# A change to a kernel

A Trainium2 kernel in raw Bass. Each change is traced through the code before it is run; then its result is given, and at the end why.

## The inputs

From the reference program:

~~~python
kernel_name = 'mk_conv_preact_d4_conv_nhwc256_r4_08f536'
~~~

The reference program's inputs, by name, type and shape:

~~~text
x: float32 [8, 16, 16, 64]
L0_conv_weight: float32 [144, 16, 16]
L0_conv_bias: float32 [16, 16]
L0_conv_gamma: float32 [16]
L0_conv_beta: float32 [16]
L0_conv_alpha: float32 [1]
L1_conv_Wq: float32 [64, 64]
L1_conv_Wk: float32 [64, 64]
L1_conv_Wv: float32 [64, 64]
L1_conv_w_lr: float32 [64]
L1_conv_w_forget: float32 [64]
L1_conv_w_eta: float32 [64]
L1_conv_w1_0: float32 [64, 128]
L1_conv_w2_0: float32 [128, 64]
L1_conv_w1_1: float32 [64, 128]
L1_conv_w2_1: float32 [128, 64]
L2_conv_W_qkv: float32 [192, 64]
L3_conv_in_w: float32 [64, 192]
L3_conv_in_b: float32 [192]
L3_conv_out_w: float32 [64, 64]
L3_conv_out_b: float32 [64]
L3_conv_gamma: float32 [64]
L3_conv_beta: float32 [64]
~~~

## The kernel

This version passes the check below. Parts that the changes do not touch are left out, as marked.

~~~python
from contextlib import ExitStack
import numpy as np
import concourse.bass as bass
from concourse import mybir
F32 = mybir.dt.float32
BF16 = mybir.dt.bfloat16
ALU = mybir.AluOpType
ACT = mybir.ActivationFunctionType
AX_X = mybir.AxisListType.X
B, H, W, C = 8, 16, 16, 64
BH, J = 2, 4
HW = H * W
POS = J * HW
NT = 2 * POS
P = 128
E1 = 128
NS = H
TOK = B * W
NK = 9
PADW = H + 6
NHD = 8
BANK = 512
GEPS = 1e-5
GC = 0.044715
GS = float(np.sqrt(2.0 / np.pi))
FILL = (1, 1, 1, 2)
POOL_SET = {"inv512": 1, "xpad": 2, "zero": 3, "bd": 10, "kv": 12, "scan": 16}
GRAD_SCALE = 2.0 / (W * C)
MAX_LR = 0.1
CONST_COLS = {}
def _const_layout():
    at = 0
    for name, width in (("ident", P), ("pair_half", P), ("sum16", P), ("ones64", P), ("dup64", P), ("head_sel", BH * NHD),
# ... lines 34 to 40 left out
def _param_layout():
    at = 0
    for name, width in (("conv_bias", 2), ("conv_gamma", 2), ("conv_beta", 2), ("conv_alpha", 1), ("wk", P), ("wv", P),
                        ("wq", P), ("gates", 6), ("mats_e", 3 * C), ("w1_0", E1), ("attn_q", P),
                        ("attn_k", P), ("attn_v", P), ("scan_w", 3 * P), ("scan_b", 3), ("out_w", P), ("out_b", 1),
# ... lines 46 to 50 left out
def conv_attn_scan_kernel(nc, xs_d, band_d, const_d, param_d, out_d):
    ctx = ExitStack()
    with ctx:
# ... lines 54 to 56 left out
        def sem(name):
            if name not in sems:
                sems[name] = ctx.enter_context(nc.semaphore(name))
            return sems[name]
        ps = ctx.enter_context(nc.psum_tensor("ps", [P, 8, BANK], F32))
        psf = ps[:, :, :].rearrange("p b n -> p (b n)")
        const = sb("const_sb", [P, NCONST])
        param = sb("param_sb", [P, NPARAM])
        def cst(name, rows=P):
            a, b = CONST_COLS[name]
            return const[0:rows, a:b]
# ... lines 68 to 70 left out
        ident = cst("ident")
        def carve(arena):
            at = [0]
            def take(*dims):
                n = int(np.prod(dims))
# ... lines 76 to 85 left out
        conv_cols, mem_cols, att_cols = carve(arena_conv), carve(arena_mem), carve(arena_att)
# ... lines 87 to 100 left out
        xc = sb("xc", [P, POS])
# ... lines 102 to 108 left out
        qt = sb("qt", [P, POS])
# ... lines 110 to 114 left out
        vals = sb("vals", [6, J * NS])
        eta_e = sb("eta_e", [P, NS * 8])
        keep_e = sb("keep_e", [P, NS * 8])
        eta_d = sb("eta_d", [P, NS * J])
        keep_d = sb("keep_d", [P, NS * J])
        keep_now = sb("keep_now", [P, 12])
        lrn = sb("lrn", [P, NS])
        lrh = sb("lrh", [P, NS])
        we = mem_cols(3, 8 * C)
        w10 = mem_cols(J * E1)
        wd = mem_cols(3, J * E1)
        qe = mem_cols(3, 8 * C)
        q10 = mem_cols(J * E1)
# ... lines 128 to 142 left out
        k_inv = sb("k_inv", [P, 2 * J * BH])
        q_inv = sb("q_inv", [P, 2 * J * BH])
# ... lines 145 to 153 left out
        wme = sb("wme", [P, 3, C])
        wms = sb("wms", [P, 3, C])
        w11s = sb("w11s", [P, 2, C])
        w10s = sb("w10s", [P, E1])
        w10m = sb("w10m", [P, E1])
        w11m = sb("w11m", [P, E1])
        uf = sb("uf", [P, NT])
        hf = sb("hf", [P, POS])
        xh = sb("xh", [P, POS])
# ... lines 163 to 173 stand in the diff
        inp = mem_again(B * ROW)
        sw = mem_again(B * ROW)
        rw = att_again(B * ROW)
        lam_b = att_again(HW * (B + 1))
        inp_b = att_again(HW * (B + 1))
        fb = conv_again(HW * (B + 1))
        rb = sb("rb", [P, HW * (B + 1)])
        tot = conv_again(NT)
        xrow = mem_again(2, J, P)
        sig_i = vbd
        silu = ktok
        og = uf
# ... lines 186 to 188 left out
        ysq = qt
        yv = sb("yv", [P, 2 * B])
        xo = xh[:, :].rearrange("p (q j n) -> p q j n", q=2, j=J)
        NWC = 4
        def seq_w(buf, lo, hi):
            return buf[:, :].rearrange("p (b w s) -> p b s w", w=W, s=H + 1)[:, lo:hi, 1:H + 1, :]
        def seq_b(buf, n):
            return buf[:, :].rearrange("p (w h s) -> p s h w", w=W, h=H)[:, 1 + 2 * n:3 + 2 * n]
        def seqs_b(buf, wc):
            n = W // NWC * H * (B + 1)
            return buf[:, wc * n:(wc + 1) * n]
        def bhw(ap, n=B):
# ... lines 201 to 206 stand in the diff
            sp.dma_start(xs[:, :, :], xs_d).then_inc(sem("x_in"), 16)
            sp.dma_start(const[:, :], const_d).then_inc(sem("const_in"), 16)
            sp.dma_start(band[:, :], band_d).then_inc(sem("band_in"), 16)
            sp.dma_start(param[:, :], param_d).then_inc(sem("param_in"), 16)
            for q in range(2):
                sp.wait_ge(sem("xo_ready"), q + 1)
                sp.dma_start(out_d[:, q, :, :], xo[:, q, :, :]).then_inc(sem("out_done"), 16)
            sp.wait_ge(sem("out_done"), 32)
        @block.gpsimd
        def _(pool):
# ... lines 217 to 226 left out
            pool.memset(kpad[:, :, :, :], 0.0).then_inc(sem("pool_set"), 1)
            pool.memset(vpad[:, :, :, :], 0.0).then_inc(sem("pool_set"), 1)
            pool.wait_ge(sem("q_inv"), 1)
            pool.tensor_copy(hf[:, :].rearrange("p (n c) -> p n c", c=C),
                             q_inv[:, :].unsqueeze(2).broadcast_to([P, 2 * J * BH, C])).then_inc(sem("q_spread"), 1)
            pool.wait_ge(sem("const_in"), 16)
            pool.wait_ge(sem("coef_ready"), 1)
            with pool.Fori(0, NS) as t:
# ... lines 235 to 238 left out
                pool.tensor_tensor(spread_now[:, :], cst("block_j"), lrh[:, bass.ds(t, 1)].broadcast_to([P, J]),
# ... lines 240 to 242 left out
                pool.tensor_tensor(k_fbd[:, :].rearrange("p (j n) -> p j n", j=J),
                                   ktok[:, bass.ts(t, P)].unsqueeze(1).broadcast_to([P, J, P]),
                                   spread_now[:, :].unsqueeze(2).broadcast_to([P, J, P]), ALU.mult).then_inc(sem("k_fbd"), 1)
                def kept_part(m, new, done):
                    pool.wait_ge(sem(new), t + 1)
                    pool.tensor_tensor(qe[:, m, :].rearrange("p (b d) -> p b d", b=8),
                                       we[:, m, :].rearrange("p (b d) -> p b d", b=8),
                                       keep_now[:, 0:8].unsqueeze(2).broadcast_to([P, 8, C]),
                                       ALU.mult).then_inc(sem(done), 1)
                kept_part(1, "w11_new", "q_11")
                kept_part(2, "w21_new", "q_21")
# ... lines 254 to 256 left out
                kept_part(0, "w20_new", "q_20")
                pool.wait_ge(sem("w10_new"), t + 1)
                pool.tensor_tensor(q10[:, :].rearrange("p (j e) -> p j e", j=J), w10[:, :].rearrange("p (j e) -> p j e", j=J),
                                   keep_now[:, 8:12].unsqueeze(2).broadcast_to([P, J, E1]),
                                   ALU.mult).then_inc(sem("q_10"), 1)
                pool.wait_ge(sem("h1_tok"), t + 1)
# ... lines 263 to 277 stand in the diff
            act.activation(sq[:, :, :], xs[:, :, :], ACT.Square).then_inc(sem("sq0"), 1)
            act.wait_ge(sem("const_in"), 16)
            act.wait_ge(sem("gvar0"), 1)
            act.activation(gst[:, 3, :], gst[:, 2, :], ACT.Sqrt, bias=cst("eps")).then_inc(sem("gstd0"), 1)
            act.wait_ge(sem("cvar"), 1)
            act.activation(csm[:, 2, :], csm[:, 1, :], ACT.Sqrt, bias=cst("eps")).then_inc(sem("cstd"), 1)
            act.wait_ge(sem("caff"), 1)
            for m in range(2):
                act.activation(relu_p[:, m, :], ps[:, m, :], ACT.Relu, bias=csm[:, 5, m:m + 1], scale=csm[:, 4, m:m + 1])
                act.activation(relu_n[:, m, :], ps[:, m, :], ACT.Relu, bias=csm[:, 7, m:m + 1],
                               scale=csm[:, 6, m:m + 1]).then_inc(sem("relu"), 1)
            act.wait_ge(sem("x1_tp"), 1)
            act.activation(xc[:, :], psf[:, 2 * BANK:4 * BANK], ACT.Copy).then_inc(sem("x1_ready"), 1)
            act.wait_ge(sem("nvar"), 1)
            act.activation(nsm[:, 2, :], nsm[:, 1, :], ACT.Sqrt, bias=cst("eps")).then_inc(sem("nstd"), 1)
            act.preload_act_table_set("gelu_apprx_tanh_and_others")
            act.wait_ge(sem("gate_done"), 1)
            act.activation(gates[:, :], psf[0:6, 0:POS], ACT.Tanh, scale=0.5).then_inc(sem("gate_sig"), 1)
            act.wait_ge(sem("kq_done"), 1)
            act.activation(sq[:, :, :], ps[:, 2:4, :], ACT.Square).then_inc(sem("kq_sq"), 1)
            act.preload_act_table_set("sqrt_and_others")
            act.activation(kraw[:, :], psf[:, 2 * BANK:4 * BANK], ACT.Copy).then_inc(sem("kraw"), 1)
            act.wait_ge(sem("kq_sum"), 1)
            act.activation(k_inv[:, :], ps[:, 6, 0:2 * J * BH], ACT.Sqrt).then_inc(sem("kq_norm"), 1)
            act.wait_ge(sem("kq_done"), 2)
            act.activation(sq[:, :, :], ps[:, 4:6, :], ACT.Square).then_inc(sem("kq_sq"), 1)
            act.activation(qraw[:, :], psf[:, 4 * BANK:6 * BANK], ACT.Copy).then_inc(sem("qraw"), 1)
            act.wait_ge(sem("kq_sum"), 2)
            act.activation(q_inv[:, :], ps[:, 6, 2 * J * BH:4 * J * BH], ACT.Sqrt).then_inc(sem("kq_norm"), 1)
            act.preload_act_table_set("gelu_apprx_tanh_and_others")
            act.wait_ge(sem("pool_set"), POOL_SET["bd"] - 2)
            act.wait_ge(sem("v_done"), 1)
            for b2 in range(BH):
                act.activation(vbd[:, :].rearrange("p (t j g w) -> p g t j w", t=NS, j=J, g=BH)[64 * b2:64 * b2 + 64, b2],
                               psf[64 * b2:64 * b2 + 64, 4 * BANK:6 * BANK].rearrange("p (j t w) -> p t j w", j=J, t=NS),
                               ACT.Copy).then_inc(sem("v_ready"), 1)
            for half, bank in ((0, 6), (1, 4)):
                act.wait_ge(sem("ktok_tp"), half + 1)
                act.activation(ktok[:, half * POS:(half + 1) * POS], psf[:, bank * BANK:(bank + 2) * BANK], ACT.Copy)\
                   .then_inc(sem("ktok_ready"), 1)
            with act.Fori(0, NS) as t:
                def hidden(i, done, ready, kept):
                    act.wait_ge(sem(done), t + 1)
                    act.activation(act_u[:, i, :], ps[:, 4, P * i:P * i + P], ACT.Gelu_apprx_tanh).then_inc(sem(ready), 1)
                    act.activation(z_sq[:, i, :], ps[:, 4, P * i:P * i + P], ACT.Square)
                    act.activation(z_cp[:, i, :], ps[:, 4, P * i:P * i + P], ACT.Copy).then_inc(sem(kept), 1)
                def tanh(i, y, th):
                    act.wait_ge(sem(y), t + 1)
                    act.activation(z_t[:, i, :], z_y[:, i, :], ACT.Tanh, scale=GS * GC).then_inc(sem(th), 1)
# ... lines 327 to 329 left out
                def turned(m, bank, tp, cp):
                    act.wait_ge(sem(tp), t + 1)
                    act.activation(wd[:, m, :], ps[:, bank, :], ACT.Copy).then_inc(sem(cp), 1)
                def token_rows(out, bank, col, tp, done):
                    act.wait_ge(sem(tp), t + 1)
                    act.activation(out, ps[:, bank, col:col + P], ACT.Copy).then_inc(sem(done), 1)
# ... lines 336 to 343 left out
                token_rows(h1_tok[:, :], 7, 0, "h1_tp", "h1_tok")
                tanh(1, "y1", "tanh1")
                tanh_sq(1, "tanh1", "t2_1")
                token_rows(u_tok[:, 1, :], 7, P, "u1_tp", "u1_tok")
# ... lines 348 to 359 stand in the diff
            act.activation(aq[:, :], psf[:, 0:2 * BANK], ACT.Copy).then_inc(sem("aq_ready"), 1)
            act.wait_ge(sem("pool_set"), POOL_SET["kv"])
            act.wait_ge(sem("aqkv_done"), 3)
            act.activation(vpad[:, :, 3:3 + H, 3:3 + W], bhw(psf[:, 4 * BANK:6 * BANK], J), ACT.Copy).then_inc(sem("av_ready"), 1)
            act.wait_ge(sem("sub_ready"), 1)
            act.activation(att[:, :, :], att[:, :, :], ACT.Exp, scale=float((C // NHD) ** -0.5)).then_inc(sem("exp_done"), 1)
            act.wait_ge(sem("att_ready"), 1)
            for n in range(NK):
                if n >= 2:
                    act.wait_ge(sem("att_tp"), n - 1)
                act.activation(attx[n % 2][:, :].rearrange("p (h d) -> p h d", d=C // NHD),
# ... lines 371 to 376 stand in the diff
                act.activation(seq_w(lam, 2 * n, 2 * n + 2), bhw(ps[:, n, :], 2), ACT.Sigmoid, bias=par("scan_b")[:, 0:1])\
                   .then_inc(sem("lam_ready"), 1)
                act.activation(seq_b(lam_b, n), bhw(ps[:, n, :], 2), ACT.Sigmoid, bias=par("scan_b")[:, 0:1])\
                   .then_inc(sem("lam_b"), 1)
                act.wait_ge(sem("feat_done"), 2 * n + 2)
                act.activation(sig_i[:, n * BANK:(n + 1) * BANK], ps[:, 4 + n, :], ACT.Sigmoid, bias=par("scan_b")[:, 1:2])\
                   .then_inc(sem("sig_ready"), 1)
            for n in range(4):
                act.wait_ge(sem("feat_done"), 8 + n + 1)
                act.activation(og[:, n * BANK:(n + 1) * BANK], ps[:, n, :], ACT.Sigmoid, bias=par("scan_b")[:, 2:3])\
                   .then_inc(sem("og_ready"), 1)
                act.wait_ge(sem("inp_ready"), n + 1)
                act.activation(seq_b(inp_b, n), seq_w(inp, 2 * n, 2 * n + 2), ACT.Copy).then_inc(sem("inp_b"), 1)
            act.preload_act_table_set("sqrt_and_others")
# ... lines 391 to 395 left out
            act.activation(yv[:, :], yv[:, :], ACT.Sqrt, scale=1.0 / C, bias=cst("eps")).then_inc(sem("ystd"), 1)
        @block.vector
        def _(dve):
            linked = [0]
            def link(ins):
                linked[0] += 1
                ins.then_inc(sem("dve_link"), 1)
                dve.wait_ge(sem("dve_link"), linked[0])
            dve.wait_ge(sem("gsum0"), 1)
            dve.tensor_reduce(gst[:, 0, :], ps[:, 0, :].rearrange("p (g k) -> p g k", k=2), AX_X, ALU.add)
            link(dve.tensor_reduce(gst[:, 1, :], ps[:, 1, :].rearrange("p (g k) -> p g k", k=2), AX_X, ALU.add))
            link(dve.tensor_tensor(gst[:, 2, :], gst[:, 0, :], gst[:, 0, :], ALU.mult))
            dve.tensor_tensor(gst[:, 2, :], gst[:, 1, :], gst[:, 2, :], ALU.subtract).then_inc(sem("gvar0"), 1)
            dve.wait_ge(sem("gstd0"), 1)
            link(dve.reciprocal(gst[:, 3, :], gst[:, 3, :]))
            def group_cols(row):
                return gst[:, row, :].rearrange("p (b g) -> p b g", b=B).unsqueeze(3).broadcast_to([P, B, C // 2, 2])
            dve.wait_ge(sem("pool_set"), POOL_SET["xpad"])
            for q in range(2):
                inner = xpad[:, q, :, 1:C + 1].rearrange("p b (g k) -> p b g k", k=2)
                link(dve.tensor_tensor(inner, xs[:, q, :].rearrange("p (b g k) -> p b g k", b=B, k=2), group_cols(0), ALU.subtract))
                dve.tensor_tensor(inner, inner, group_cols(3), ALU.mult).then_inc(sem("xpad_ready"), 1)
            dve.wait_ge(sem("param_in"), 16)
            for m in range(2):
                dve.wait_ge(sem("conv_done"), m + 1)
                link(dve.bn_stats(cstat[:, m, :], ps[:, m, :]))
                link(dve.bn_aggr(cmv[:, m, :], cstat[:, m, :]))
            mean, var = cmv[:, :, 0], cmv[:, :, 1]
            link(dve.tensor_tensor(csum[:, 0, :], mean, par("conv_bias"), ALU.add))
            link(dve.tensor_tensor(csum[:, 1, :], csum[:, 0, :], csum[:, 0, :], ALU.mult))
            dve.tensor_tensor(csum[:, 1, :], csum[:, 1, :], var, ALU.add).then_inc(sem("csum"), 1)
# ... lines 427 to 443 left out
            def group_norm(n):
                for j in range(J):
                    dve.bn_stats(nst[:, j, :], xc[:, j * HW:(j + 1) * HW]).then_inc(sem("bn_part"), 1)
                dve.wait_ge(sem("bn_part"), J * (n + 1))
                for j in range(J):
                    last = dve.bn_aggr(nmv[:, j, :], nst[:, j, :])
# ... lines 450 to 452 left out
                dve.tensor_tensor(nsm[:, 7, :], nsm[:, 4, :], nmv[:, :, 1], ALU.add).then_inc(sem("npart"), 1)
# ... lines 454 to 464 left out
            for m, new, buf in ((0, "w20_new", we), (1, "w11_new", we), (2, "q_21", qe)):
                dve.tensor_copy(buf[:, m, :].rearrange("p (b d) -> p b d", b=8),
                                par("mats_e")[:, m * C:(m + 1) * C].unsqueeze(1).broadcast_to([P, 8, C])).then_inc(sem(new), 1)
            dve.tensor_copy(w10[:, :].rearrange("p (j e) -> p j e", j=J), par("w1_0").unsqueeze(1).broadcast_to([P, J, E1]))\
               .then_inc(sem("w10_new"), 1)
# ... lines 470 to 476 left out
            dve.tensor_copy(nrm[:, :].rearrange("p (n c) -> p n c", c=C),
                            k_inv[:, :].unsqueeze(2).broadcast_to([P, 2 * J * BH, C])).then_inc(sem("k_spread"), 1)
# ... lines 479 to 486 left out
            dve.tensor_scalar(lrh[:, :], ps[:, 7, 384:384 + NS], 0.5, None, ALU.mult).then_inc(sem("coef_ready"), 1)
# ... lines 488 to 490 left out
            for b2 in range(BH):
                s = slice(64 * b2, 64 * b2 + 64)
                last = dve.tensor_tensor(kbd[:, :].rearrange("p (t j g w) -> p g t j w", t=NS, j=J, g=BH)[s, b2],
                                         kraw[s, :].rearrange("p (j t w) -> p t j w", j=J, t=NS),
                                         psf[s, 0:2 * BANK].rearrange("p (j t w) -> p t j w", j=J, t=NS), ALU.mult)
            last.then_inc(sem("kbd_ready"), 1)
# ... lines 497 to 501 left out
            dve.tensor_tensor(qt[:, :], qraw[:, :], psf[:, 2 * BANK:4 * BANK], ALU.mult).then_inc(sem("qt_ready"), 1)
# ... lines 503 to 505 left out
            with dve.Fori(0, NS) as t:
# ... lines 507 to 519 left out
                def slope_1(i, t2):
                    dve.wait_ge(sem(t2), t + 1)
                    dve.scalar_tensor_tensor(z_s1[:, i, :], z_t2[:, i, :], -1.0, z_cp[:, i, :], ALU.add, ALU.mult).then_inc(sem("slope"), 1)
# ... lines 523 to 530 left out
                def by_pair(out, col, tp, done, scale):
                    dve.wait_ge(sem(tp), t + 1)
                    dve.scalar_tensor_tensor(out[:, :].rearrange("p (j n) -> p j n", j=J),
                                             ps[:, 7, col:col + P].unsqueeze(1).broadcast_to([P, J, P]), scale,
                                             cst("block_j").unsqueeze(2).broadcast_to([P, J, P]), ALU.mult, ALU.mult)\
                       .then_inc(sem(done), 1)
                def updated(m, grad, q, done):
                    dve.wait_ge(sem(grad), t + (1 if m < 3 else 2))
                    dve.wait_ge(sem(q), t + 1)
                    if m < 3:
                        dve.tensor_tensor(we[:, m, :], ps[:, m, :], qe[:, m, :], ALU.add).then_inc(sem(done), 1)
                    else:
                        dve.tensor_tensor(w10[:, :], ps[:, 3, :], q10[:, :], ALU.add).then_inc(sem(done), 1)
                mom_scale(1)
                updated(2, "g21", "q_21", "w21_new")
                dve.wait_ge(sem("h1_ps"), t + 1)
                for b2 in range(BH):
                    last = dve.tensor_tensor(halves(h1bd[:, :], b2), halves(ps[:, 5, 0:P], b2),
                                             halves(kbd[:, bass.ts(t, P)], b2), ALU.add)
                last.then_inc(sem("h1_ready"), 1)
# ... lines 551 to 559 left out
                for b2 in range(BH):
                    last = dve.tensor_tensor(halves(rbd[:, :], b2), halves(ps[:, 5, P:2 * P], b2), halves(h1mv[:, :], b2), ALU.add)
                last.then_inc(sem("r_ready"), 1)
# ... lines 563 to 567 left out
                dve.scalar_tensor_tensor(dz[:, 1, :], z_g[:, 1, :], 1.0, ps[:, 4, 2 * P:3 * P], ALU.add, ALU.mult).then_inc(sem("dz1_ready"), 1)
# ... lines 569 to 571 left out
                for b2 in range(BH):
                    last = dve.scalar_tensor_tensor(halves(dhbd[:, :], b2), halves(ps[:, 5, 2 * P:3 * P], b2), 0.5,
                                                    halves(rbd[:, :], b2), ALU.mult, ALU.add)
                last.then_inc(sem("dh1_ready"), 1)
                mom_scale(3)
                dve.wait_ge(sem("du0_done"), t + 1)
                dve.scalar_tensor_tensor(dz[:, 0, :], z_g[:, 0, :], 1.0, ps[:, 4, 3 * P:4 * P], ALU.add, ALU.mult).then_inc(sem("dz0_ready"), 1)
                by_pair(dh_fbd, 3 * P, "dh1_tp", "dh_fbd", lrn[:, bass.ds(t, 1)])
# ... lines 580 to 598 stand in the diff
            dve.tensor_scalar(wout[0:C, :], par("out_w")[0:C, 0:C], par("ln_gamma")[0:C], None, ALU.mult).then_inc(sem("wout"), 1)
            dve.wait_ge(sem("pool_set"), POOL_SET["kv"] - 1)
            dve.wait_ge(sem("aqkv_done"), 2)
            dve.tensor_copy(kpad[:, :, 3:3 + H, 3:3 + W], bhw(psf[:, 2 * BANK:4 * BANK], J)).then_inc(sem("ak_ready"), 1)
            dve.wait_ge(sem("ak_ready"), 1)
            dve.wait_ge(sem("aq_ready"), 1)
            def gate_chunk(wc):
                n = W // NWC
                dve.wait_ge(sem("og_ready"), 4)
                dve.wait_ge(sem("sum_done"), wc + 1)
# ... lines 609 to 625 stand in the diff
            link(dve.reciprocal(rs[:, :], rs[:, :]))
            dve.tensor_tensor(att[:, :, :], att[:, :, :], rs[:, :].unsqueeze(1).broadcast_to([P, NK, P]), ALU.mult)\
               .then_inc(sem("att_ready"), 1)
# ... lines 629 to 640 stand in the diff
            dve.tensor_copy(cm[:, 0:C], cst("center_neg"))
            dve.tensor_copy(cm[:, C:2 * C], ps[:, 6, 0:C])
            link(dve.tensor_copy(bout[:, :], ps[:, 6, C:2 * C]))
            dve.tensor_tensor(xrow[:, :, :, :].rearrange("p q j (g c) -> p (q j g) c", c=C),
                              psf[:, 4 * BANK:6 * BANK].rearrange("p (n c) -> p n c", c=C),
                              bout[:, :].unsqueeze(1).broadcast_to([P, 16, C]), ALU.add).then_inc(sem("xrow_ready"), 1)
            for n in range(4):
# ... lines 648 to 651 left out
                dve.scalar_tensor_tensor(silu[:, cols], ps[:, 4 + n, :], par("scan_b")[:, 1:2], sig_i[:, cols], ALU.add, ALU.mult)\
                   .then_inc(sem("silu"), 1)
                dve.wait_ge(sem("silu"), n + 1)
                for b in (2 * n, 2 * n + 1):
                    last = dve.scalar_tensor_tensor(seq_w(inp, b, b + 1)[:, 0], seq_w(lam, b, b + 1)[:, 0], -1.0,
                                                    bhw(silu)[:, b], ALU.add, ALU.mult)
                last.then_inc(sem("inp_ready"), 1)
                dve.wait_ge(sem("inp_ready"), n + 1)
                dve.tensor_tensor_scan(sw[:, rows], lam[:, rows], inp[:, rows], 0.0, ALU.mult, ALU.add)
                dve.tensor_tensor_scan(rw[:, rows][:, ::-1], lam[:, rows][:, ::-1], inp[:, rows][:, ::-1], 0.0, ALU.mult, ALU.add)\
                   .then_inc(sem("scan_w"), 1)
            dve.wait_ge(sem("lam_b"), 4)
# ... lines 664 to 674 stand in the diff
                                  ALU.add).then_inc(sem("yvar"), 1)
# ... lines 676 to 687 stand in the diff
            pe.wait_ge(sem("x_in"), 16)
            for q in range(2):
                pe.matmul(ps[:, 0, :], inv512[:, :], xs[:, q, :], start=(q == 0), stop=(q == 1))
            pe.wait_ge(sem("sq0"), 1)
            for q in range(2):
                mm = pe.matmul(ps[:, 1, :], inv512[:, :], sq[:, q, :], start=(q == 0), stop=(q == 1))
            mm.then_inc(sem("gsum0"), 1)
            pe.wait_ge(sem("band_in"), 16)
            pe.wait_ge(sem("const_in"), 16)
            for m in range(2):
                for q in range(2):
                    pe.wait_ge(sem("xpad_ready"), q + 1)
                    for d in range(3):
                        mm = pe.matmul(ps[:, m, :], bandv[:, q, d, m, :], xpad[:, q, :, d:d + C],
                                       start=(q == 0 and d == 0), stop=(q == 1 and d == 2))
                mm.then_inc(sem("conv_done"), 1)
            pe.wait_ge(sem("csum"), 1)
            pe.matmul(ps[:, 2, 0:4], cst("sum16"), csum[:, :, :].rearrange("p s m -> p (s m)"), start=True, stop=True)\
# ... lines 706 to 708 left out
            for j in range(J):
                for q in range(2):
                    col = 2 * BANK + j * HW + q * P
                    mm = pe.transpose(psf[:, col:col + P], xs[:, q, j * P:(j + 1) * P], ident)
            mm.then_inc(sem("x1_tp"), 1)
            def keep_warm(bank, n):
                for _ in range(n):
                    pe.matmul(ps[:, bank, :], zero_bf[:, 0:P], zero_bf[:, :], start=True, stop=True)
            pe.wait_ge(sem("pool_set"), POOL_SET["zero"])
            keep_warm(0, 8)
            def norm_group(n):
                pe.wait_ge(sem("npart"), n + 1)
                pe.matmul(ps[:, 7, 0:2 * J], cst("pair_half"), nsm[:, 6:8, :].rearrange("p s j -> p (s j)"), start=True, stop=True)\
                  .then_inc(sem("ngroup"), 1)
            norm_group(0)
            keep_warm(0, 6)
            pe.wait_ge(sem("param_in"), 16)
            pe.wait_ge(sem("xn_ready"), J)
            def project(bank, w, src):
                for n in range(2):
                    mm = pe.matmul(ps[:, bank + n, :], w, src[:, n * BANK:(n + 1) * BANK], start=True, stop=True)
                return mm
            for n in range(2):
                mm = pe.matmul(ps[0:6, n, :], par("gates"), xn[:, n * BANK:(n + 1) * BANK], start=True, stop=True)
            mm.then_inc(sem("gate_done"), 1)
            project(2, par("wk"), xn).then_inc(sem("kq_done"), 1)
            project(4, par("wq"), xn).then_inc(sem("kq_done"), 1)
            def square_sums(col):
                for i in range(2 * J):
                    mm = pe.matmul(ps[:, 6, col + BH * i:col + BH * i + BH], sq[:, i // J, (i % J) * P:(i % J + 1) * P],
                                   cst("ones64")[:, 0:P:64], start=True, stop=True)
                return mm
            def turn_all(at, src):
                for i in range(2 * J):
                    mm = pe.transpose(psf[:, at * BANK + i * P:at * BANK + (i + 1) * P], src[:, i * P:(i + 1) * P], ident)
                return mm
# ... lines 745 to 753 left out
            for j in range(J):
                mm = pe.matmul(ps[:, 7, 384:384 + NS], cst("tok_sel", 6)[:, j * P:(j + 1) * P], vals[:, j * NS:(j + 1) * NS],
                               start=(j == 0), stop=(j == J - 1))
            mm.then_inc(sem("coef_ps"), 1)
            pe.wait_ge(sem("gate_sig"), 1)
            pe.wait_ge(sem("k_spread"), 1)
            turn_all(0, nrm).then_inc(sem("inv_tp"), 1)
            pe.wait_ge(sem("kq_sq"), 2)
            pe.wait_ge(sem("kq_norm"), 1)
            square_sums(2 * J * BH).then_inc(sem("kq_sum"), 1)
            pe.wait_ge(sem("qraw"), 1)
            project(4, par("wv"), xn).then_inc(sem("v_done"), 1)
            def turn_keys(bank, half):
                for t in range(NS // 2):
                    mm = pe.transpose(psf[:, bank * BANK + t * P:bank * BANK + (t + 1) * P],
                                      kbd[:, half * POS + t * P:half * POS + (t + 1) * P], ident)
                mm.then_inc(sem("ktok_tp"), 1)
# ... lines 771 to 776 left out
            turn_all(2, hf).then_inc(sem("inv_tp"), 1)
# ... lines 778 to 786 left out
            with pe.Fori(0, NS) as t:
                def per_pair(bank, col, w, x):
                    for j in range(J):
                        mm = pe.matmul(ps[:, bank, col + 32 * j:col + 32 * j + 32], w[:, P * j:P * j + P],
# ... lines 791 to 794 left out
                def turn_weights(bank, m):
                    for j in range(J):
                        mm = turn(bank, P * j, we[:, m, P * j:P * j + P])
# ... lines 798 to 801 left out
                pe.wait_ge(sem("w10_new"), t + 1)
                for j in range(J):
                    mm = pe.matmul(ps[:, 4, 32 * j:32 * j + 32], w10[:, P * j:P * j + P], kbd[:, bass.ds(t * P + 32 * j, 32)],
                                   start=True, stop=True)
                mm.then_inc(sem("z0_done"), 1)
                gradient(2, u_tok[:, 1, :], r_fbd, 1).then_inc(sem("g21"), 1)
                pe.wait_ge(sem("w11_new"), t + 1)
                turn_weights(7, 1).then_inc(sem("w11_tp"), 1)
                pe.wait_ge(sem("w20_new"), t + 1)
                pe.wait_ge(sem("u0_ready"), t + 1)
                per_pair(5, 0, we[:, 0, :], act_u[:, 0, :]).then_inc(sem("h1_ps"), 1)
                pe.wait_ge(sem("w21_new"), t + 1)
# ... lines 814 to 817 left out
                keep_warm(4, FILL[0])
# ... lines 819 to 824 left out
                keep_warm(5, FILL[1])
                pe.wait_ge(sem("u1_ready"), t + 1)
                per_pair(5, P, we[:, 2, :], act_u[:, 1, :]).then_inc(sem("h2_ps"), 1)
# ... lines 828 to 830 left out
                keep_warm(4, FILL[2])
# ... lines 832 to 835 left out
                keep_warm(5, FILL[3])
                pe.wait_ge(sem("dz1_ready"), t + 1)
                per_pair(5, 2 * P, we[:, 1, :], dz[:, 1, :]).then_inc(sem("dh1_ps"), 1)
# ... lines 839 to 856 left out
                for j in range(J):
                    mm = pe.matmul(ps[:, 3, P * j:P * j + P], k_fbd[:, P * j:P * j + P], dz_tok[:, 0, :], start=False, stop=False,
                                   skip_group_check=True)
                mm.then_inc(sem("g10"), 1)
                pe.wait_ge(sem("scaled"), 4 * t + 2)
                pe.wait_ge(sem("dh_fbd"), t + 1)
                gradient(0, u_tok[:, 0, :], dh_fbd, 0)
# ... lines 864 to 872 stand in the diff
                    bh, half = n // 2, n % 2
                    if i:
                        pe.wait_ge(sem("uf_ready"), 4 * i)
                    pe.matmul(ps[:, n, :], w[64 * bh:64 * bh + 64, :], src[64 * bh:64 * bh + 64, half * BANK:(half + 1) * BANK],
                              start=True, stop=True).then_inc(sem("zf_done"), 1)
            def down(w, bank, i):
                for n in range(4):
                    bh, half = n // 2, n % 2
# ... lines 881 to 888 stand in the diff
            norm_group(1)
            pe.wait_ge(sem("xn_ready"), 2 * J)
            project(0, par("attn_q"), xn).then_inc(sem("aqkv_done"), 1)
            project(2, par("attn_k"), xn).then_inc(sem("aqkv_done"), 1)
            project(4, par("attn_v"), xn).then_inc(sem("aqkv_done"), 1)
# ... lines 894 to 904 stand in the diff
                a0 = (2 if n % 2 else 0) * BANK
                pe.wait_ge(sem("attx_ready"), n + 1)
                for i in range(8):
                    mm = pe.transpose(psf[:, a0 + i * P:a0 + (i + 1) * P], attx[n % 2][:, i * P:(i + 1) * P], ident)
                mm.then_inc(sem("att_tp"), 1)
            pe.wait_ge(sem("av_ready"), 1)
            pe.wait_ge(sem("att_ready"), 1)
            turn_att(0)
# ... lines 913 to 922 stand in the diff
                    col = 4 * BANK + (q * J + j) * P
                    pe.transpose(psf[:, col:col + P], xc[:, j * HW + q * P:j * HW + (q + 1) * P], ident)
            pe.wait_ge(sem("wout"), 1)
            pe.matmul(ps[:, 6, 0:C], cst("center_neg_t", C), wout[0:C, :], start=True, stop=True)
# ... lines 927 to 933 stand in the diff
                pe.matmul(ps[:, bank, :], par("scan_w")[64 * bh:64 * bh + 64, f * P:(f + 1) * P],
                          xn[64 * bh:64 * bh + 64, half * BANK:(half + 1) * BANK], start=True, stop=True).then_inc(sem("feat_done"), 1)
            for n in range(4):
                feature(0, n, n)
                if n == 0:
                    pe.wait_ge(sem("xrow_ready"), 1)
                feature(1, n, 4 + n)
# ... lines 941 to 958 stand in the diff
                for i in range(4 * n, 4 * n + 4):
                    mm = pe.matmul(psf[:, i * P:(i + 1) * P], tot[:, i * P:(i + 1) * P], cm[:, :], start=True, stop=True)
                mm.then_inc(sem("out_mm"), 1)
def _constants():
# ... lines 963 to 968 left out
    put("ident", np.eye(P))
# ... lines 970 to 972 left out
    put("dup64", i[:, None] % 64 == i[None] % 64)
    put("head_sel", i[:, None] // 8 == np.arange(BH * NHD)[None])
# ... lines 975 to 979 left out
    half = np.zeros((6, 2, BH, 64), np.float32)
    tok = np.zeros((6, J, J, BH, W), np.float32)
    for b2 in range(BH):
        half[3 * b2 + 2, 0, b2] = 1
        half[3 * b2 + 1, 1, b2] = 1
        for j in range(J):
            tok[3 * b2, j, j, b2] = 1
    put("half_sel", half.reshape(6, -1))
    put("tok_sel", tok.reshape(6, -1))
    one = [(-MAX_LR / W * GRAD_SCALE / 2, -MAX_LR * GRAD_SCALE / 2), (-0.5 / W, 0.5), (0.5 / W, 0.5)]
# ... lines 990 to 997 left out
def kernel(x, L0_conv_weight, L0_conv_bias, L0_conv_gamma, L0_conv_beta, L0_conv_alpha, L1_conv_Wq, L1_conv_Wk, L1_conv_Wv,
# ... lines 999 to 1002 left out
    xs = np.asarray(x).reshape(BH, J, 2, P, C).transpose(3, 2, 1, 0, 4)
# ... lines 1004 to 1047 left out
~~~

## The check

Each version is built for the chip and then run in the instruction-level simulator with its race detector on. The run must end, and the outputs must be finite and agree with the reference within bounds. A version can fail by a data race, a semaphore race, a deadlock, NaN or inf, wrong values, a read of memory that it has not written, or a refusal by the build. The simulator fills memory that was never written with NaN and refuses most reads of bytes that still belong to an earlier tile.

## Change 1, to the kernel above

~~~diff
--- before.py
+++ after.py
@@ -163,11 +163,12 @@
         aq = kraw
         kpad = att_cols(J, PADW, PADW)
         vpad = att_cols(J, PADW, PADW)
-        prod = att_cols(2, POS)
+        prod2 = att_cols(2, POS)
         mx = att_cols(P)
         att = att_cols(NK, P)
         rs = att_cols(P)
         attx = (qraw, qt)
+        prod = (prod2[:, 0], prod2[:, 1], uf[:, 0:POS], uf[:, POS:2 * POS])
         ROW = W * (H + 1)
         mem_again, att_again, conv_again = carve(arena_mem), carve(arena_att), carve(arena_conv)
         lam = mem_again(B * ROW)
@@ -201,6 +202,9 @@
             return ap.rearrange("p (b h w) -> p b h w", b=n, h=H)
         def halves(buf_cols, b2):
             return buf_cols.rearrange("p (j g w) -> p j g w", j=J, g=BH)[64 * b2:64 * b2 + 64, :, b2, :]
+        def shifted(buf, n):
+            dy, dx = 3 * (n // 3), 3 * (n % 3)
+            return buf[:, :, dy:dy + H, dx:dx + W]
         block = ctx.enter_context(nc.Block())
         @block.sync
         def _(sp):
@@ -263,15 +267,30 @@
                 pool.tensor_tensor(h1_fbd[:, :].rearrange("p (j n) -> p j n", j=J),
                                    h1_tok[:, :].unsqueeze(1).broadcast_to([P, J, P]),
                                    spread_now[:, :].unsqueeze(2).broadcast_to([P, J, P]), ALU.mult).then_inc(sem("h1_fbd"), 1)
+            pool.wait_ge(sem("aq_ready"), 1)
+            pool.wait_ge(sem("ak_ready"), 1)
+            for n in range(1, NK, 3):
+                if n >= 4:
+                    pool.wait_ge(sem("qk_tp"), n - 3)
+                pool.tensor_tensor(bhw(prod[n % 4], J), bhw(aq[:, :], J), shifted(kpad, n), ALU.mult).then_inc(sem("qk_pool"), 1)
             pool.wait_ge(sem("hf_done"), 2)
             for buf, n in ((lam, H), (inp, H), (lam_b, B), (inp_b, B)):
                 if buf is lam_b:
-                    pool.wait_ge(sem("av_done"), NK)
+                    for k in range(NK // 2):
+                        pool.wait_ge(sem("pv_ready"), 2 * k + 2)
+                        a, b = prod[2 * k % 4], prod[(2 * k + 1) % 4]
+                        pool.tensor_tensor(a, a, b, ALU.add).then_inc(sem("pair_ready"), 1)
+                    pool.wait_ge(sem("av_done"), NK // 2 + 1)
                 pool.memset(buf[:, :].rearrange("p (n s) -> p n s", s=n + 1)[:, :, 0], 0.0).then_inc(sem("pool_set"), 1)
             for n in range(4):
                 cols = slice(2 * n * ROW, 2 * (n + 1) * ROW)
                 pool.wait_ge(sem("scan_w"), n + 1)
                 pool.tensor_tensor(sw[:, cols], sw[:, cols], rw[:, cols], ALU.add).then_inc(sem("sw_ready"), 1)
+            for wc in range(NWC):
+                pool.wait_ge(sem("scan_b"), wc + 1)
+                pool.tensor_tensor(seqs_b(fb, wc), seqs_b(fb, wc), seqs_b(rb, wc), ALU.add).then_inc(sem("sb_ready"), 1)
+            pool.wait_ge(sem("scaled_out"), 1)
+            pool.tensor_tensor(xo[:, 0], xo[:, 0], xrow[:, 0], ALU.add).then_inc(sem("xo_ready"), 1)
         @block.scalar
         def _(act):
             act.wait_ge(sem("x_in"), 16)
@@ -348,12 +367,14 @@
                 token_rows(dz_tok[:, 1, :], 6, 2 * P, "dz1_tp", "dz1_tok")
                 token_rows(dz_tok[:, 0, :], 6, 3 * P, "dz0_tp", "dz0_tok")
             act.wait_ge(sem("wm_tp"), 1)
-            act.activation(w10m[:, :], ps[:, 4, 0:E1], ACT.Copy, scale=1.0 / B)
-            act.activation(w11m[:, :], ps[:, 4, E1:2 * E1], ACT.Copy).then_inc(sem("wm_ready"), 1)
+            act.activation(w10m[:, :], ps[:, 4, 0:E1], ACT.Copy, scale=1.0 / B).then_inc(sem("wm_ready"), 1)
             for i in range(2):
                 for n in range(4):
                     act.wait_ge(sem("zf_done"), 4 * i + n + 1)
                     act.activation(uf[:, n * BANK:(n + 1) * BANK], ps[:, n, :], ACT.Gelu_apprx_tanh).then_inc(sem("uf_ready"), 1)
+                if i == 0:
+                    act.wait_ge(sem("wm_tp"), 2)
+                    act.activation(w11m[:, :], ps[:, 6, 0:E1], ACT.Copy).then_inc(sem("wm_ready"), 1)
             act.wait_ge(sem("nvar"), 2)
             act.activation(nsm[:, 2, :], nsm[:, 1, :], ACT.Sqrt, bias=cst("eps")).then_inc(sem("nstd"), 1)
             act.wait_ge(sem("aqkv_done"), 1)
@@ -371,6 +392,7 @@
                                att[:, n, :].unsqueeze(2).broadcast_to([P, P, C // NHD]), ACT.Copy).then_inc(sem("attx_ready"), 1)
             act.wait_ge(sem("nvar"), 3)
             act.activation(nsm[:, 2, :], nsm[:, 1, :], ACT.Sqrt, bias=cst("eps")).then_inc(sem("nstd"), 1)
+            act.preload_act_table_set("sigmoid_and_others")
             act.wait_ge(sem("pool_set"), POOL_SET["scan"])
             for n in range(4):
                 act.wait_ge(sem("feat_done"), 2 * n + 1)
@@ -580,19 +602,20 @@
                 updated(1, "g11", "q_11", "w11_new")
                 updated(3, "g10", "q_10", "w10_new")
                 updated(0, "g20", "q_20", "w20_new")
+            dve.wait_ge(sem("w11_new"), NS + 1)
+            dve.wait_ge(sem("w20_new"), NS + 1)
+            link(dve.tensor_reduce(wms[:, 0:2, :], we[:, 0:2, :].rearrange("p m (b d) -> p m d b", b=8), AX_X, ALU.add))
+            dve.tensor_scalar(w11s[:, :, :], wms[:, 1, :].unsqueeze(1).broadcast_to([P, 2, C]), 1.0 / B, None, ALU.mult)
+            dve.tensor_scalar(wme[:, 0, :], wms[:, 0, :], 1.0 / B, None, ALU.mult).then_inc(sem("wm_sum"), 1)
             dve.wait_ge(sem("g21"), NS + 1)
             dve.wait_ge(sem("q_21"), NS + 1)
-            dve.tensor_tensor(we[:, 2, :], ps[:, 2, :], qe[:, 2, :], ALU.add).then_inc(sem("w21_new"), 1)
-            dve.wait_ge(sem("w10_new"), NS + 1)
-            dve.wait_ge(sem("w21_new"), NS + 1)
-            dve.tensor_reduce(wms[:, :, :], we[:, :, :].rearrange("p m (b d) -> p m d b", b=8), AX_X, ALU.add)
-            link(dve.tensor_reduce(w10s[:, :], w10[:, :].rearrange("p (j e) -> p e j", j=J), AX_X, ALU.add))
-            dve.tensor_scalar(w11s[:, :, :], wms[:, 1, :].unsqueeze(1).broadcast_to([P, 2, C]), 1.0 / B, None, ALU.mult)
-            dve.tensor_scalar(wme[:, :, :], wms[:, :, :], 1.0 / B, None, ALU.mult).then_inc(sem("wm_sum"), 1)
+            link(dve.tensor_tensor(we[:, 2, :], ps[:, 2, :], qe[:, 2, :], ALU.add))
+            link(dve.tensor_reduce(wms[:, 2, :], we[:, 2, :].rearrange("p (b d) -> p d b", b=8), AX_X, ALU.add))
+            dve.tensor_scalar(wme[:, 2, :], wms[:, 2, :], 1.0 / B, None, ALU.mult).then_inc(sem("wm_sum"), 1)
             dve.wait_ge(sem("hf_done"), 1)
-            link(dve.tensor_tensor(hf[:, :], psf[:, 4 * BANK:6 * BANK], qt[:, :], ALU.add))
-            dve.tensor_tensor(xh[:, :], xc[:, :], hf[:, :], ALU.add).then_inc(sem("hf_ready"), 1)
+            dve.tensor_tensor(hf[:, :], psf[:, 4 * BANK:6 * BANK], qt[:, :], ALU.add).then_inc(sem("hf_ready"), 1)
             dve.wait_ge(sem("hf_ready"), 1)
+            link(dve.tensor_tensor(xh[:, :], xc[:, :], hf[:, :], ALU.add))
             dve.wait_ge(sem("hf_done"), 2)
             link(dve.tensor_tensor(xc[:, :], psf[:, 6 * BANK:8 * BANK], xh[:, :], ALU.add))
             group_norm(1)
@@ -609,17 +632,22 @@
                 dve.tensor_tensor(bhw(tot)[:, :, :, wc * n:(wc + 1) * n],
                                   ps[:, 4 + wc, :].rearrange("p (b w h) -> p b h w", b=B, w=n),
                                   bhw(og[:, :])[:, :, :, wc * n:(wc + 1) * n], ALU.mult).then_inc(sem("tot_ready"), 1)
-            def shifted(buf, n):
-                dy, dx = 3 * (n // 3), 3 * (n % 3)
-                return buf[:, :, dy:dy + H, dx:dx + W]
+            def head_sums(n):
+                dve.wait_ge(sem("qk_tp"), n + 1)
+                dve.tensor_reduce(att[:, n, :], psf[:, (n % 2) * 2 * BANK:(n % 2 + 1) * 2 * BANK].rearrange("p (n d) -> p n d", d=C // NHD),
+                                  AX_X, ALU.add).then_inc(sem("score_done"), 1)
             for n in range(NK):
+                if n % 3 != 1:
+                    if n >= 4:
+                        dve.wait_ge(sem("qk_tp"), n - 3)
+                    dve.tensor_tensor(bhw(prod[n % 4], J), bhw(aq[:, :], J), shifted(kpad, n), ALU.mult).then_inc(sem("qk_dve"), 1)
                 if n >= 2:
-                    dve.wait_ge(sem("score_done"), n - 1)
-                dve.tensor_tensor(bhw(prod[:, n % 2, :], J), bhw(aq[:, :], J), shifted(kpad, n), ALU.mult).then_inc(sem("qk_ready"), 1)
+                    head_sums(n - 2)
+            head_sums(NK - 2)
+            head_sums(NK - 1)
             dve.wait_ge(sem("score_done"), NK)
-            s_all = psf[:, 0:NK * P]
-            link(dve.tensor_reduce(mx[:, :], s_all.rearrange("p (k n) -> p n k", k=NK), AX_X, ALU.max))
-            dve.tensor_tensor(att[:, :, :], s_all.rearrange("p (k n) -> p k n", k=NK),
+            link(dve.tensor_reduce(mx[:, :], att[:, :, :].rearrange("p k n -> p n k"), AX_X, ALU.max))
+            dve.tensor_tensor(att[:, :, :], att[:, :, :],
                               mx[:, :].unsqueeze(1).broadcast_to([P, NK, P]), ALU.subtract).then_inc(sem("sub_ready"), 1)
             dve.wait_ge(sem("exp_done"), 1)
             link(dve.tensor_reduce(rs[:, :], att[:, :, :].rearrange("p k n -> p n k"), AX_X, ALU.add))
@@ -629,12 +657,12 @@
             dve.wait_ge(sem("av_ready"), 1)
             for n in range(NK):
                 dve.wait_ge(sem("att_tp"), n + 1)
-                if n >= 2:
-                    dve.wait_ge(sem("av_done"), n - 1)
+                if n >= 4:
+                    dve.wait_ge(sem("av_done"), n // 2 - 1)
                 a0 = (2 if n % 2 else 0) * BANK
-                dve.tensor_tensor(bhw(prod[:, n % 2, :], J), bhw(psf[:, a0:a0 + 2 * BANK], J), shifted(vpad, n), ALU.mult)\
+                dve.tensor_tensor(bhw(prod[n % 4], J), bhw(psf[:, a0:a0 + 2 * BANK], J), shifted(vpad, n), ALU.mult)\
                    .then_inc(sem("pv_ready"), 1)
-            dve.wait_ge(sem("av_done"), NK)
+            dve.wait_ge(sem("av_done"), NK // 2 + 1)
             link(dve.tensor_tensor(xc[:, :], psf[:, 4 * BANK:6 * BANK], xc[:, :], ALU.add))
             group_norm(2)
             dve.wait_ge(sem("xrow_tp"), 1)
@@ -664,11 +692,10 @@
             dve.wait_ge(sem("inp_b"), 4)
             for wc in range(NWC):
                 f, r, la, x = (seqs_b(buf, wc) for buf in (fb, rb, lam_b, inp_b))
-                dve.tensor_tensor_scan(f, la, x, 0.0, ALU.mult, ALU.add).then_inc(sem("scan_b"), 1)
+                dve.tensor_tensor_scan(f, la, x, 0.0, ALU.mult, ALU.add)
                 dve.tensor_tensor_scan(r[:, ::-1], la[:, ::-1], x[:, ::-1], 0.0, ALU.mult, ALU.add).then_inc(sem("scan_b"), 1)
-                if wc:
-                    gate_chunk(wc - 1)
-            gate_chunk(NWC - 1)
+            for wc in range(NWC):
+                gate_chunk(wc)
             for n in range(4):
                 dve.wait_ge(sem("ysq"), n + 1)
                 dve.tensor_reduce(yv[:, 4 * n:4 * n + 4], ysq[:, n * 4 * C:(n + 1) * 4 * C].rearrange("p (i c) -> p i c", c=C), AX_X,
@@ -676,12 +703,14 @@
             dve.wait_ge(sem("ystd"), 1)
             link(dve.reciprocal(yv[:, :], yv[:, :]))
             for q in range(2):
-                for b in range(B):
-                    col = (2 * b + q) * 2 * C + C
-                    g, j = b // J, b % J
-                    last = dve.scalar_tensor_tensor(xo[:, q, j, g * C:(g + 1) * C], psf[:, col:col + C], yv[:, 2 * b + q:2 * b + q + 1],
-                                                    xrow[:, q, j, g * C:(g + 1) * C], ALU.mult, ALU.add)
-                last.then_inc(sem("xo_ready"), 1)
+                o = xo[:, q, :, :].rearrange("p j (g c) -> p g j c", g=BH)
+                pr = psf[:, 0:4 * BANK].rearrange("p (g j q s c) -> p q s g j c", g=BH, j=J, q=2, s=2)[:, q, 1]
+                rstd = yv[:, :].rearrange("p (g j q) -> p q g j", g=BH, j=J)[:, q].unsqueeze(3).broadcast_to([P, BH, J, C])
+                last = dve.tensor_tensor(o, pr, rstd, ALU.mult)
+                last.then_inc(sem("scaled_out"), 1)
+            dve.wait_ge(sem("scaled_out"), 2)
+            dve.wait_ge(sem("xo_ready"), 1)
+            dve.tensor_tensor(xo[:, 1], xo[:, 1], xrow[:, 1], ALU.add).then_inc(sem("xo_ready"), 1)
         @block.tensor
         def _(pe):
             pe.wait_ge(sem("pool_set"), POOL_SET["inv512"])
@@ -864,9 +893,11 @@
                 gradient(0, u_tok[:, 0, :], dh_fbd, 1).then_inc(sem("g20"), 1)
             pe.matmul(ps[:, 2, BANK // 2:], u_tok[:, 1, :], r_fbd[:, BANK // 2:], start=False, stop=False,
                       skip_group_check=True).then_inc(sem("g21"), 1)
-            pe.wait_ge(sem("wm_sum"), 1)
-            pe.matmul(ps[:, 4, 0:E1], cst("dup64"), w10s[:, :], start=True, stop=True)
-            pe.transpose(ps[:, 4, E1:2 * E1], w11s[:, :, :].rearrange("p g d -> p (g d)"), ident).then_inc(sem("wm_tp"), 1)
+            pe.wait_ge(sem("w10_new"), NS + 1)
+            for j in range(J):
+                mm = pe.matmul(ps[:, 4, 0:E1], cst("dup64"), w10[:, j * E1:(j + 1) * E1], start=(j == 0), stop=(j == J - 1))
+            mm.then_inc(sem("wm_tp"), 1)
+            keep_warm(5, 4)
             pe.wait_ge(sem("wm_ready"), 1)
             def up(w, src, i):
                 for n in range(4):
@@ -881,8 +912,14 @@
                     pe.wait_ge(sem("uf_ready"), 4 * i + n + 1)
                     mm = pe.matmul(ps[64 * bh:64 * bh + 64, bank + half, :], w, uf[:, n * BANK:(n + 1) * BANK], start=True, stop=True)
                 mm.then_inc(sem("hf_done"), 1)
+            pe.wait_ge(sem("w21_new"), NS)
             up(w10m, qt, 0)
+            pe.wait_ge(sem("wm_sum"), 1)
+            pe.transpose(ps[:, 6, 0:E1], w11s[:, :, :].rearrange("p g d -> p (g d)"), ident).then_inc(sem("wm_tp"), 1)
             down(wme[:, 0, :], 4, 0)
+            pe.wait_ge(sem("wm_sum"), 2)
+            pe.wait_ge(sem("wm_ready"), 2)
+            keep_warm(7, 5)
             pe.wait_ge(sem("hf_ready"), 1)
             up(w11m, hf, 1)
             down(wme[:, 2, :], 6, 1)
@@ -894,11 +931,13 @@
             pe.wait_ge(sem("aq_ready"), 1)
             pe.wait_ge(sem("ak_ready"), 1)
             for n in range(NK):
-                pe.wait_ge(sem("qk_ready"), n + 1)
-                for i in range(8):
-                    col = P * n + 16 * i
-                    mm = pe.matmul(psf[:, col:col + 16], prod[:, n % 2, i * P:(i + 1) * P], cst("head_sel"), start=True, stop=True)
-                mm.then_inc(sem("score_done"), 1)
+                if n % 3 == 1:
+                    pe.wait_ge(sem("qk_pool"), n // 3 + 1)
+                else:
+                    pe.wait_ge(sem("qk_dve"), n + 1 - (n + 1) // 3)
+                if n >= 2:
+                    pe.wait_ge(sem("score_done"), n - 1)
+                turn_all((n % 2) * 2, prod[n % 4]).then_inc(sem("qk_tp"), 1)
             def turn_att(n):
                 if n >= 2:
                     pe.wait_ge(sem("pv_ready"), n - 1)
@@ -913,10 +952,17 @@
             for n in range(NK):
                 if n + 1 < NK:
                     turn_att(n + 1)
-                pe.wait_ge(sem("pv_ready"), n + 1)
+                if n % 2 == 0 and n + 1 < NK:
+                    continue
+                if n % 2:
+                    pe.wait_ge(sem("pair_ready"), n // 2 + 1)
+                else:
+                    pe.wait_ge(sem("pv_ready"), n + 1)
                 for i in range(2):
-                    mm = pe.matmul(ps[:, 4 + i, :], ident, prod[:, n % 2, i * BANK:(i + 1) * BANK], start=(n == 0), stop=(n == NK - 1))
+                    mm = pe.matmul(ps[:, 4 + i, :], ident, prod[n // 2 * 2 % 4][:, i * BANK:(i + 1) * BANK],
+                                   start=(n == 1), stop=(n == NK - 1))
                 mm.then_inc(sem("av_done"), 1)
+            keep_warm(0, 12)
             norm_group(2)
             for q in range(2):
                 for j in range(J):
@@ -927,7 +973,7 @@
             pe.matmul(ps[:, 6, C:2 * C], par("ln_beta")[0:C].broadcast_to([C, P]), par("out_w")[0:C, 0:C], start=True, stop=False)
             pe.matmul(ps[:, 6, C:2 * C], par("out_b")[0:C].broadcast_to([C, P]), cst("ident", C)[:, 0:C], start=False, stop=True)\
               .then_inc(sem("xrow_tp"), 1)
-            keep_warm(0, 7)
+            keep_warm(0, 3)
             pe.wait_ge(sem("xn_ready"), 3 * J)
             def feature(f, n, bank):
                 bh, half = n // 2, n % 2
@@ -941,18 +987,16 @@
             for n in range(4):
                 pe.wait_ge(sem("lam_b"), n + 1)
                 feature(2, n, n)
+            pe.wait_ge(sem("silu"), 4)
+            keep_warm(4, 7)
             pe.wait_ge(sem("sw_ready"), 4)
-            pe.wait_ge(sem("silu"), 4)
             for wc in range(NWC):
                 n = W // NWC
                 pe.matmul(ps[:, 4 + wc, :], ident,
                           sw[:, :].rearrange("p (b w s) -> p b w s", b=B, w=W)[:, :, wc * n:(wc + 1) * n, 1:], start=True, stop=False)
-            for wc in range(NWC):
-                for i, buf in enumerate((fb, rb)):
-                    pe.wait_ge(sem("scan_b"), 2 * wc + i + 1)
-                    mm = pe.matmul(ps[:, 4 + wc, :], ident, seqs_b(buf, wc).rearrange("p (n s) -> p s n", s=B + 1)[:, 1:, :],
-                                   start=False, stop=(i == 1))
-                mm.then_inc(sem("sum_done"), 1)
+                pe.wait_ge(sem("sb_ready"), wc + 1)
+                pe.matmul(ps[:, 4 + wc, :], ident, seqs_b(fb, wc).rearrange("p (n s) -> p s n", s=B + 1)[:, 1:, :],
+                          start=False, stop=True).then_inc(sem("sum_done"), 1)
             pe.wait_ge(sem("og_ready"), 4)
             pe.wait_ge(sem("tot_ready"), NWC)
             for n in range(4):
~~~

### Trace

1. The hunks, in order.
 - `prod` becomes four views: two of `prod2`, two of `uf`.
 - `shifted` moves to the outer scope.
 - Pool gains the query-key products n=1,4,7 (`qk_pool`), pair adds (`pair_ready`), `fb+rb` (`sb_ready`) and a final add into `xo[:,0]`.
 - ACT splits `wm_ready` into two increments, w10m from bank 4 and w11m from bank 6, and preloads the sigmoid set.
 - DVE sums `we[:,0:2]` first (`wm_sum` 1), then updates and sums `we[:,2]` (`wm_sum` 2). The last `w21_new` increment goes, and so do `w10s` sums. `hf_ready` moves ahead of xh.
 - DVE `head_sums` reduces banks 0-3 into att. `pv` uses four slots, `scan_b` is halved, and the output scaling is batched.
 - PE sums w10 by four matmuls into bank 4, gains keep_warm calls, waits `w21_new` NS, and starts `up(w10m, qt, 0)` before any `wm_sum` wait. Transposes into banks 0-3 replace the head_sel products. The pair matmuls and the `sb_ready` sums are new.

2. Slots of `prod` in the query-key phase. n=0 uses slot 0 (DVE), n=1 slot 1 (Pool), n=4 slot 0 (Pool) after `qk_tp` 1, n=8 slot 0 (DVE) after `qk_tp` 5. A slot's former reader is `turn_all` of n-4, which posts `qk_tp` n-3, exactly the count waited for. PE's counts: at n=8 `qk_dve` must be 9-3=6, and DVE makes n=0,2,3,5,6,8, six. At n=7 `qk_pool` must be 3. Both agree.

3. Does `uf` as slots 2 and 3 clash with its earlier use? The `down` matmuls read uf until `hf_done` 2. DVE waits `hf_done` 2 before xc, and aq and ak come after that, so the first product is later. `og = uf` is written after `feat_done` 9; PE issues features after every value matmul, which follow `pair_ready` 4. That closes it.

4. Bank reuse in the score phase: `turn_all` n writes banks 0-1 or 2-3. For n≥2 `score_done` n-1 shows that the reduction of n-2 is done. At n=8 it needs 7, posted by `head_sums(6)`, which DVE runs in trip n=8 after its own product. No cycle.

5. Value phase. DVE n=4 waits `av_done` 1, posted after pair 0; slots 0 and 1 are free then. n=5 also waits 1, n=6 waits 2, n=8 waits 3. PE at n=1 first runs `turn_att(2)` (needs `pv_ready` 1), then waits `pair_ready` 1, which needs `pv_ready` 2. Both are reachable. PE at n=8 waits `pv_ready` 9 and reads slot 0. `av_done` ends at 5 = NK//2+1, which agrees with both waits. The accumulation starts at n=1 and stops at n=8.

6. Now the end of the loop, where `pe.wait_ge(sem("wm_sum"), 1)` used to stand before everything. What did it cover? DVE posted it after the final `we[:,2]` update, and hence after the last reads of banks 0, 1, 2 and 3. The new order on PE is: `w10_new` NS+1, the bank 4 matmuls, `keep_warm(5, 4)`, `wm_ready` 1, `w21_new` NS, then `up(w10m, qt, 0)`. In `up`, n=0..3 writes `ps[:, n, :]` with `start=True`, and i=0 takes no further wait.

7. How far has DVE come when PE passes? The last trip ends `updated(1…)`, `updated(3…)`, `updated(0, "g20", "q_20", "w20_new")`. `w10_new` gets one initial increment and NS in the loop, so NS+1=17 is posted by `updated(3)`. `updated(0)` is the next DVE instruction and computes `we[:,0] = ps[:,0,:] + qe[:,0]`, reading all of bank 0. `w10_new` 17 says nothing about it.

8. Does `w21_new` NS cover more? The initial copies send `q_21`, not `w21_new`, for m=2. Each trip posts one, so it stands at 16 after the update near the start of trip 15. PE already waited for t+1=16 inside trip 15. The wait is met before it is reached. The post-loop update `link(dve.tensor_tensor(we[:, 2, :], ps[:, 2, :], qe[:, 2, :], ALU.add))` posts only `dve_link`, which PE does not wait on here.

9. Could ACT carry the order? `wm_ready` 1 follows `wm_tp` 1, posted by PE itself; ACT's printed path after the loop waits on nothing from DVE before it. Could left-out lines in PE's loop cover it? `w20_new` 17 is posted by an instruction that waits for `g20`, posted by PE's last gradient at the end of the trip. The bank 2 update waits for `g21` NS+1, posted by the matmul after the loop. No earlier wait can prove either read done, and from there to `up` every PE line is printed.

10. So PE's n=0 write of bank 0 is unordered with `updated(0)`, and its n=2 write of bank 2 is unordered with the final `we[:,2]` update. The second lies further along DVE: two waits, a 1024-element reduction and two scalings precede it. The Trainium skill's PSUM page states that a TensorE write and a VectorE read of one bank and quadrant at once raise a collision, with wrong data for the reader. Even without overlap in time, an early write replaces the gradient that `we[:,2]` is to take.

11. Bank 1 is safe: `updated(1)` precedes `updated(3)` on DVE's strict FIFO. Bank 3 is read by the very instruction that posts `w10_new`.

12. Remaining places. The bank 6 transpose waits `wm_sum` 1 and follows ACT's last dz0 copy, earlier on ACT than `wm_ready` 1. `keep_warm(0, 12)` follows `pv_ready` 9, so bank 0's last value read is done. `keep_warm(4, 7)` follows `silu` 4. `sb_ready` is one per chunk, matching wc+1; `scan_b` now counts one per chunk too. Pool's operands are all in SBUF. `xo_ready` 1 comes from Pool, and DVE waits for it before posting the second. No hang shows.

13. Weighing: the missing order in steps 7 to 10 holds on every schedule, since no semaphore path joins the reads of banks 0 and 2 to the writes of `up`. Corrupt weights would be a consequence only. The forecast is a data race on PSUM, met first at bank 0 or bank 2 when the final readout begins.

Verdict before the run: it fails with a data race (chance of passing: 5 in 100).

### Result

The version failed with a data race.

~~~text
PsumBankConflict: PSUM bank conflict (core 0): PE WRITE(ps) and the earlier DVE READ(ps) both use PSUM bank 0, partitions 0-31, and nothing orders them: the earlier instruction is DVE instruction #485 and engine PE is only synchronized with DVE instructions through #484.
Prior Instruction I-577 : DVE TensorTensor wait:S[q_20]>=R[DVE_tmp_491] out=[dt.float32@arena_mem_set:[[7680, 128], [1, 512]]] in=[dt.float32@ps_set:[[4096, 128], [1, 512]], dt.float32@arena_mem_set+3584:[[7680, 128], [1, 512]]] op=AluOpType.add  update:S[w20_new]++1
Current Instruction I-1095 :  PE Matmult wait:S[w21_new]>=16 out=[dt.float32@ps_set:[[4096, 128], [1, 512]]] in=[dt.float32@qt_set:[[1024, 64], [1, 512]], dt.float32@w10m_set:[[128, 64], [1, 128]]] start_tensor_calc=True stop_tensor_calc=True tile_size=(64, 128) tile_position=(0, 0)  update:S[zf_done]++1
~~~

## Trying a fix

Steps 7 and 10 found this. DVE #485 is `updated(0)` posting `w20_new`; PE's #484 is `updated(3)`, known through `w10_new` 17. `S[w21_new]>=16` adds nothing. The repair must cover banks 0 and 2, so the final bank 2 update posts `w21_new` 17 for PE.

~~~diff
--- before.py
+++ after.py
@@ -610,5 +610,6 @@
             dve.wait_ge(sem("g21"), NS + 1)
             dve.wait_ge(sem("q_21"), NS + 1)
-            link(dve.tensor_tensor(we[:, 2, :], ps[:, 2, :], qe[:, 2, :], ALU.add))
+            dve.tensor_tensor(we[:, 2, :], ps[:, 2, :], qe[:, 2, :], ALU.add).then_inc(sem("w21_new"), 1)
+            dve.wait_ge(sem("w21_new"), NS + 1)
             link(dve.tensor_reduce(wms[:, 2, :], we[:, 2, :].rearrange("p (b d) -> p d b", b=8), AX_X, ALU.add))
             dve.tensor_scalar(wme[:, 2, :], wms[:, 2, :], 1.0 / B, None, ALU.mult).then_inc(sem("wm_sum"), 1)
@@ -913,5 +914,5 @@
                     mm = pe.matmul(ps[64 * bh:64 * bh + 64, bank + half, :], w, uf[:, n * BANK:(n + 1) * BANK], start=True, stop=True)
                 mm.then_inc(sem("hf_done"), 1)
-            pe.wait_ge(sem("w21_new"), NS)
+            pe.wait_ge(sem("w21_new"), NS + 1)
             up(w10m, qt, 0)
             pe.wait_ge(sem("wm_sum"), 1)
~~~

The loop posts `w21_new` NS times and the final update once more, so NS+1 is reachable. DVE waits for `w20_new` NS+1 before that update, hence one PE wait orders the reads of banks 0 and 2. The update needs only `g21` and `q_21`, both independent of `up`, so no cycle arises. DVE keeps its own wait before the reduction. The remaining risk is a later fault that the first stop hid. Chance of passing: 90 in 100.

The patched version passed the check.

The run confirms that the race is cured, though not on a chip, where the patched version was not run. The bank 2 order was not tested alone. "The update needs only `g21` and `q_21`" is false: it also stands behind `w11_new` and `w20_new` at NS + 1 and a `link`. Matmuls n=0 and n=1 lose their overlap with that update. `w20_new` NS + 1 before `up`, with `w21_new` NS + 1 at its n=2, would order less.

## Why change 1 failed

A TensorE write may reach a PSUM bank, in a given 32-partition quadrant, only when a wait that PE has passed puts it after the last read there by another engine: the count was posted by that read or by an instruction ordered after it, on the same engine or through others. The rule comes from the engines running independently, with only semaphores between them. Before the change, the single wait for `wm_sum` 1 ahead of `up` protected banks 0 to 3.

A chip could be harmed: nothing in the failing code orders the pair, so the outcome depends on timing.

The trace in hindsight. Steps 6 to 8 decided it: the removed `wm_sum` wait, the `w10_new` count that stops one DVE instruction short of the bank 0 read, and the `w21_new` count already met inside trip 15.

One count in step 10 is short: four printed waits, on `w11_new`, `w20_new`, `g21` and `q_21`, stand between `updated(0)` and the bank 2 update, besides the one inside `link`, not two. The verdict does not rest on it.

The result settles the bank 0 doubt. The message did not report the bank 2 fault of step 10. That fault rests on the code, and the patched version closes it because the bank 2 update itself posts the count that PE waits for. Step 9 reasoned past left-out loop lines soundly.

To carry over. When a change replaces one late semaphore wait by earlier ones, list every PSUM bank read that the old wait covered and check for each that some new count waited for before the write is posted by that read, by a compute instruction or a drain after it in the reader's queue order, or by an instruction of another engine that had waited for such a count.
